# A change to a kernel

A Trainium2 kernel in Tile for eight cores. Each change is traced through the code before it is run; then its result is given, and at the end why.

## The inputs

From the reference program:

~~~python
kernel_name = 'mk_seq_postln_d1_jaxref_r8_803af0'
_drawn_inputs = setup_float32
def setup_float32(seed: int=0):
    np.random.seed(seed)
    _w = jnp.asarray
    def _L0_attn_setup():
        import jax, jax.numpy as jnp
        import numpy as np
        NUM_HEADS = 16
        HIDDEN = 128
        HEAD_DIM = HIDDEN // NUM_HEADS
        def _rope_cos_sin(S, head_dim):
            inv = 1.0 / 10000.0 ** (jnp.arange(0, head_dim, 2, dtype=jnp.float32) / head_dim)
            t = jnp.arange(S, dtype=jnp.float32)
            ang = jnp.outer(t, inv)
            return (jnp.cos(ang), jnp.sin(ang))
        def _apply_rope(x, cos, sin):
            B, S, nh, hd = x.shape
            xr = x[..., 0::2]
            xi = x[..., 1::2]
            c = cos[None, :, None, :]
            s = sin[None, :, None, :]
            or_ = xr * c - xi * s
            oi_ = xr * s + xi * c
            return jnp.stack([or_, oi_], axis=-1).reshape(B, S, nh, hd)
        key = jax.random.key(0)
        k1, k2, k3, k4, k5 = jax.random.split(key, 5)
        std = 1.0 / np.sqrt(HIDDEN)
        return {'x': jax.random.normal(k1, (2, 256, HIDDEN), dtype=jnp.float32), 'wq': jax.random.normal(k2, (HIDDEN, HIDDEN), dtype=jnp.float32) * std, 'wk': jax.random.normal(k3, (HIDDEN, HIDDEN), dtype=jnp.float32) * std, 'wv': jax.random.normal(k4, (HIDDEN, HIDDEN), dtype=jnp.float32) * std, 'wo': jax.random.normal(k5, (HIDDEN, HIDDEN), dtype=jnp.float32) * std}
    _L0_attn_in = _L0_attn_setup()
    def _L0_ffn_setup():
        import jax, jax.numpy as jnp
        import numpy as np
        key = jax.random.key(0)
        kx, kw = jax.random.split(key)
        x = jax.random.normal(kx, (32, 512, 128), dtype=jnp.float32)
        weight = jax.random.normal(kw, (128, 128), dtype=jnp.float32) * 0.01
        return {'x': x, 'weight': weight}
    _L0_ffn_in = _L0_ffn_setup()
    _d = {'L0_attn_x': _L0_attn_in['x'], 'L0_attn_wq': _L0_attn_in['wq'], 'L0_attn_wk': _L0_attn_in['wk'], 'L0_attn_wv': _L0_attn_in['wv'], 'L0_attn_wo': _L0_attn_in['wo'], 'L0_ffn_weight': _L0_ffn_in['weight']}
    _x0 = _d['L0_attn_x']
    _d['L0_attn_x'] = jax.random.normal(jax.random.fold_in(jax.random.key(0), 1), (16, 512, 128), dtype=_x0.dtype)
    del _x0
    return _d
def setup_float32(seed=0):
    import zlib
    import numpy as np
    out = dict(_drawn_inputs(seed))
    spreads = {}
    factors = {}
    for name, (base, spread) in spreads.items():
        noise = np.random.default_rng([zlib.crc32(name.encode()), seed]).standard_normal(out[name].shape)
        drawn = base * np.exp(spread * noise) if base else spread * noise
        out[name] = jnp.asarray(drawn.astype(out[name].dtype))
    for name, factor in factors.items():
        out[name] = (out[name] * factor).astype(out[name].dtype)
    return out
def setup_inputs():
    return {k: jnp.asarray(v).astype(jnp.bfloat16) for k, v in setup_float32(0).items()}
~~~

## The kernel

This version passes the check below.

~~~python
from contextlib import ExitStack
import ml_dtypes
import numpy as np
import concourse.bass as bass
from concourse import mybir
F32 = mybir.dt.float32
BF16 = mybir.dt.bfloat16
I32 = mybir.dt.int32
ALU = mybir.AluOpType
ACTF = mybir.ActivationFunctionType
AX = mybir.AxisListType
ENG = mybir.EngineType
S = 512
H = 128
NH = 16
HD = 8
EPS = 1e-5
GRP = 3
EARLY = (2, 2, 2, 2)
SHORT = 38
BLOCKS = [(0, 0, 256), (0, 256, 256), (1, 0, 256), (1, 256, 128), (1, 384, 96), (1, 480, 32)]
LAST = len(BLOCKS) - 1
NP = 16
LIMIT = 70.0
def input_shard_spec():
    return {"L0_attn_x": (("core_a", "core_b", "hbm"), None, None)}
def _consts():
    o = np.arange(128)
    inv = 1.0 / 10000.0 ** (np.arange(0, HD, 2, dtype=np.float32) / HD)
    ang = np.outer(inv[(o % HD) // 2], np.arange(S, dtype=np.float32))
    cos = np.cos(ang)
    sin = np.sin(ang) * np.where(o % 2 == 0, -1.0, 1.0)[:, None]
    kmask = np.zeros((128, 4), np.float32)
    hsum = np.zeros((128, NH), np.float32)
    for r in range(128):
        kmask[r, (r % 32) // 8] = 1.0
        hsum[r, r // 8] = 1.0
    bf = lambda v: np.ascontiguousarray(np.concatenate(v, axis=1).astype(ml_dtypes.bfloat16))
    return bf([cos[:, :256], sin[:, :256], kmask, hsum]), bf([cos[:, 256:], sin[:, 256:]])
def kernel(tc, ins, outs):
    nc = tc.nc
    x, wq, wk, wv, wo, wf = (ins[k] for k in ("L0_attn_x", "L0_attn_wq", "L0_attn_wk", "L0_attn_wv", "L0_attn_wo", "L0_ffn_weight"))
    out = outs[0]
    c0, c1 = _consts()
    c0_d = nc.inline_tensor(c0, "cst_0")
    c1_d = nc.inline_tensor(c1, "cst_1")
    scale = float(1.0 / np.sqrt(HD))
    with ExitStack() as es:
        cst = es.enter_context(tc.sbuf_pool(name="cst", bufs=1))
        work = es.enter_context(tc.sbuf_pool(name="work", bufs=2))
        pp = es.enter_context(tc.sbuf_pool(name="pp", bufs=NP))
        es.enter_context(tc.manual_schedule(engines={ENG.PE, ENG.Activation, ENG.DVE, ENG.SP, ENG.Pool}))
        c0_t = cst.tile([128, c0.shape[1]], BF16, name="c0_t")
        c1_t = cst.tile([128, c1.shape[1]], BF16, name="c1_t")
        w_t = {n: cst.tile([128, 128], BF16, name=f"w_{n}") for n in ("q", "k", "v", "o", "f")}
        x_t = cst.tile([128, 2, 4, H], BF16, name="x_t")
        nc.sync.dma_start(out=x_t[:, 0], in_=x[0].rearrange("(p t) h -> p t h", t=4))
        nc.sync.dma_start(out=w_t["k"][:], in_=wk[:, :])
        nc.sync.dma_start(out=w_t["q"][:], in_=wq[:, :])
        nc.sync.dma_start(out=c0_t[:], in_=c0_d[:, :])
        nc.sync.dma_start(out=c1_t[:], in_=c1_d[:, :])
        nc.sync.dma_start(out=x_t[:, 1], in_=x[1].rearrange("(p t) h -> p t h", t=4))
        nc.sync.dma_start(out=w_t["v"][:], in_=wv[:, :])
        nc.sync.dma_start(out=w_t["o"][:], in_=wo[:, :])
        nc.sync.dma_start(out=w_t["f"][:], in_=wf[:, :])
        tabs = [[c0_t[:, 0:256], c0_t[:, 256:512]], [c1_t[:, 0:256], c1_t[:, 256:512]]]
        kmask = c0_t[:, 512:516]
        hsum = c0_t[:, 516:532]
        ident_t = cst.tile([128, 128], BF16, name="ident_t")
        swap_t = cst.tile([128, 128], BF16, name="swap_t")
        ones_t = cst.tile([128, 128], BF16, name="ones_t")
        nhalf = cst.tile([128, 2], F32, name="nhalf")
        eps2 = cst.tile([128, 1], F32, name="eps2")
        slow = cst.tile([128, 256], mybir.dt.int16, name="slow")
        vpad = cst.tile([128, 2, 4, NH, 32], BF16, name="vpad")
        zero = cst.tile([128, 256], BF16, name="zero")
        ident, swap = ident_t[:], swap_t[:]
        one_t = cst.tile([128, 1], BF16, name="one_t")
        nc.vector.memset(one_t[:], 1.0)
        nc.vector.memset(ones_t[:], 1.0)
        nc.gpsimd.affine_select(out=ident_t[:], in_=ones_t[:], compare_op=ALU.is_equal, fill=0.0, base=0, pattern=[[-1, 128]], channel_multiplier=1)
        nc.scalar.preload_act_table_set("natural_log_exp_and_others")
        iv = ident_t[:].rearrange("p (i two) -> p i two", two=2)
        sv = swap_t[:].rearrange("p (i two) -> p i two", two=2)
        nc.vector.tensor_copy(out=sv[:, :, 0], in_=iv[:, :, 1])
        nc.vector.tensor_copy(out=sv[:, :, 1], in_=iv[:, :, 0])
        nc.gpsimd.memset(nhalf[:], -0.5)
        nc.gpsimd.memset(eps2[:], EPS * EPS)
        every = [cst.tile([min(128, qn), qn * 1024 // min(128, qn)], BF16, name=f"every{i}") for i, (_, _, qn) in enumerate(BLOCKS)]
        cc = es.enter_context(tc.collective(replica_groups=[list(range(8))], shared_outs=[e[:] for e in every], sems=len(BLOCKS)))
        vp = vpad[:].rearrange("p b k (g i) c -> p (b k) g i c", i=2)
        def ready_vpad(b):
            nc.gpsimd.memset(vpad[:, b], 0.0)
            nc.gpsimd.memset(vp[:, 4 * b:4 * b + 4, :, 0, 16:17], 1.0)
            nc.gpsimd.memset(vp[:, 4 * b:4 * b + 4, :, 1, 24:25], 1.0)
        ready_vpad(0)
        wT = cst.tile([128, 5, 128], BF16, name="wT")
        wT0 = cst.tile([128, 2, 128], BF16, name="wT0")
        nc.vector.memset(wT0[:], 0.0)
        xT = cst.tile([128, 2, S], BF16, name="xT")
        q_t = cst.tile([128, 2, S], BF16, name="q_t")
        k_t = cst.tile([128, 2, S], BF16, name="k_t")
        kz = cst.tile([128, 4, 2, S], BF16, name="kz")
        sq = cst.tile([128, 2, 2, S], BF16, name="sq")
        def mask(b, sl, a):
            nc.vector.tensor_scalar(kz[:, a, b, sl], k_t[:, b, sl], kmask[:, a:a + 1], None, ALU.mult)
        h0, h1, full = slice(0, 256), slice(256, 512), slice(0, 512)
        pools = ExitStack()
        pstb = pools.enter_context(tc.psum_pool(name="pstb", bufs=1, side="right"))
        with ExitStack() as first:
            pst = first.enter_context(tc.psum_pool(name="pst", bufs=1))
            wp = [pst.tile([128, 2, 128], BF16, name=f"wp{i}") for i in range(2)]
            pj = {i: (pst if i == 2 else pstb).tile([128, 256], F32, name=f"pj{i}") for i in (2, 3, 0, 1)}
            xh0 = [pstb.tile([128, 2, 64], BF16, name=f"xh{i}") for i in range(2)]
            def busy(n, i=2):
                nc.tensor.matmul(pj[i][:, 0:n], lhsT=one_t[:].to_broadcast([128, 128]), rhs=one_t[:].to_broadcast([128, n]), start=True, stop=True, skip_group_check=True)
            for n in [256] * 9 + [128]:
                busy(n)
            def xT_dst(hf):
                return xT[:, 0, 256 * hf:256 * hf + 256].rearrange("h (p t) -> h t p", t=4)
            def w_pair(n, w):
                for m, idn in enumerate((ident, swap)):
                    nc.tensor.transpose(wp[n][:, m], w_t[w][:], idn)
            def proj(i, w):
                nc.tensor.matmul(pj[i][:], lhsT=w, rhs=xT[:, 0, h0], start=True, stop=True)
            for t in range(4):
                nc.tensor.transpose(xh0[t // 2][:, t % 2], x_t[0:64, 0, t], ident_t[0:64, 0:64])
            w_pair(0, "k")
            nc.vector.tensor_copy(out=xT_dst(0)[:, 0:2], in_=xh0[0][:])
            nc.scalar.copy(out=xT_dst(0)[:, 2:4], in_=xh0[1][:])
            nc.vector.tensor_copy(out=wT0[:].rearrange("h m (j c) -> h m j c", j=4)[:, :, :, 0:8], in_=wp[0][:].rearrange("h m (j c) -> h m j c", j=4)[:, :, :, 0:8])
            w_pair(1, "q")
            busy(240, 3)
            proj(1, wT0[:, 1])
            proj(0, wT0[:, 0])
            nc.vector.tensor_copy(out=wT[:, 2:4], in_=wp[1][:])
            proj(3, wT[:, 3])
            proj(2, wT[:, 2])
            nc.vector.tensor_copy(out=wT[:, 0:2], in_=wp[0][:])
            ev = work.tile([128, 3, 2, 256], BF16, name="ev")
            ta = work.tile([128, 3, 256], BF16, name="ta")
            tb = work.tile([128, 3, 256], BF16, name="tb")
            nc.scalar.copy(out=ev[:, 0, 0], in_=pj[0][:])
            nc.scalar.copy(out=ev[:, 1, 0], in_=pj[2][:])
            nc.vector.tensor_mul(tb[:, 0], pj[1][:], tabs[0][1])
            nc.vector.tensor_mul(tb[:, 1], pj[3][:], tabs[0][1])
            nc.vector.tensor_mul(ta[:, 0], ev[:, 0, 0], tabs[0][0])
            nc.vector.tensor_mul(ta[:, 1], ev[:, 1, 0], tabs[0][0])
            nc.vector.tensor_add(kz[:, 0, 0, h0], ta[:, 0], tb[:, 0])
            nc.vector.tensor_add(q_t[:, 0, h0], ta[:, 1], tb[:, 1])
            for t in range(4):
                nc.tensor.transpose(xh0[t // 2][:, t % 2], x_t[64:128, 0, t], ident_t[64:128, 64:128])
            nc.scalar.copy(out=xT_dst(1)[:, 0:2], in_=xh0[0][:])
            nc.scalar.copy(out=xT_dst(1)[:, 2:4], in_=xh0[1][:])
            proj(0, wT[:, 0])
            proj(1, wT[:, 1])
            nc.scalar.copy(out=ev[:, 2, 0], in_=pj[0][:])
            nc.scalar.copy(out=ev[:, 2, 1], in_=pj[1][:])
            nc.vector.tensor_mul(ta[:, 2], ev[:, 2, 0], tabs[0][0])
            nc.vector.tensor_mul(tb[:, 2], ev[:, 2, 1], tabs[0][1])
            nc.vector.tensor_add(k_t[:, 0, h0], ta[:, 2], tb[:, 2])
            mask(0, h0, 1)
        ready_vpad(1)
        nc.gpsimd.memset(zero[:], 0.0)
        nc.gpsimd.memset(slow[:], 0)
        ps0 = es.enter_context(tc.psum_pool(name="ps0", bufs=1))
        pools.close()
        ps1 = es.enter_context(tc.psum_pool(name="ps1", bufs=1))
        pacc = es.enter_context(tc.psum_pool(name="pacc", bufs=1))
        pm = es.enter_context(tc.psum_pool(name="pm", bufs=1))
        def rope_half(dst, n, b, hf, bank):
            sl = (h0, h1)[hf]
            pa = bank([128, 2, 256], F32)
            for m in range(2):
                nc.tensor.matmul(pa[:, m], lhsT=wT[:, n + m], rhs=xT[:, b, sl], start=True, stop=True, skip_group_check=True)
            t1 = work.tile([128, 2, 256], BF16, name="t1")
            for m in range(2):
                nc.vector.tensor_mul(t1[:, m], pa[:, m], tabs[hf][m])
            nc.vector.tensor_add(dst[:, b, sl], t1[:, 0], t1[:, 1])
        def square(eng, n, b):
            src = (q_t, k_t)[n]
            eng.tensor_tensor(out=sq[:, n, b], in0=src[:, b], in1=src[:, b], op=ALU.mult)
        def wv_t(bank):
            t = bank([128, 1024], BF16)
            nc.tensor.transpose(t[:, 0:128], w_t["v"][:], ident)
            nc.vector.tensor_copy(out=wT[:, 4], in_=t[:, 0:128])
        def x1_t(bank):
            t = bank([128, 1024], BF16)
            for i in range(4):
                nc.tensor.transpose(t[:, i * 128:(i + 1) * 128], x_t[:, 1, i], ident)
            nc.vector.tensor_copy(out=xT[:, 1].rearrange("h (p t) -> h t p", t=4), in_=t[:, 0:512].rearrange("h (t p) -> h t p", t=4))
        def vproj(b, bank):
            pv = bank([128, S], F32)
            for kt in range(4):
                nc.tensor.matmul(pv[:, kt * 128:(kt + 1) * 128], lhsT=xT[:, b, kt * 128:(kt + 1) * 128], rhs=wT[:, 4], start=True, stop=True, skip_group_check=True)
            for i in range(2):
                src = pv[:].rearrange("p (g i d) -> p g i d", i=2, d=8)[:, :, i]
                dst = vpad[:, b].rearrange("p k (g i) c -> p (k g) i c", i=2)[:, :, i, 8 * i:8 * i + 8]
                nc.vector.tensor_copy(out=dst, in_=src)
        r1 = cst.tile([128, 2, 128], BF16, name="r1")
        r2 = cst.tile([128, 2, 128], BF16, name="r2")
        mT = cst.tile([128, 128], BF16, name="mT")
        wop = cst.tile([128, 2, 4, 32], BF16, name="wop")
        mm = cst.tile([128, 128], BF16, name="mm")
        cen = cst.tile([128, 128], BF16, name="cen")
        def ffn_a():
            s1 = work.tile([128, 128], BF16, name="s1")
            s2 = work.tile([128, 128], BF16, name="s2")
            nc.gpsimd.tensor_single_scalar(s1[:], w_t["f"][:], 0.0, ALU.is_gt)
            nc.gpsimd.tensor_single_scalar(s2[:], w_t["f"][:], 0.0, ALU.is_lt)
            nc.gpsimd.tensor_tensor(out=s1[:], in0=s1[:], in1=s2[:], op=ALU.subtract)
            nc.gpsimd.memset(wop[:], 0.0)
            nc.gpsimd.tensor_copy(out=wop[:, :, :, 0:16], in_=w_t["o"][:].rearrange("h (j p c) -> h p j c", p=2, c=16))
            nc.gpsimd.tensor_tensor(out=mT[:], in0=s1[:], in1=ident, op=ALU.add)
        def ffn_b(bank):
            nc.gpsimd.tensor_scalar(cen[:], ident, -1.0 / 128.0, None, ALU.add)
            nc.gpsimd.tensor_scalar(r1[:, 1], ident, -1.0 / 128.0, float(np.sqrt(EPS)), ALU.add, ALU.mult)
            pt = bank([128, S], F32)
            nc.tensor.matmul(pt[:, 0:128], lhsT=mT[:], rhs=cen[:], start=True, stop=True)
            nc.vector.tensor_copy(out=mm[:], in_=pt[:, 0:128])
        def ffn_c(bank):
            pg = bank([128, S], F32)
            nc.tensor.matmul(pg[:, 0:128], lhsT=cen[:], rhs=mm[:], start=True, stop=True)
            nc.vector.tensor_copy(out=r1[:, 0], in_=pg[:, 0:128])
        def ffn_d(bank):
            ph = bank([128, S], F32)
            nc.tensor.matmul(ph[:, 0:256], lhsT=w_t["o"][:], rhs=r1[:].rearrange("p a c -> p (a c)"), start=True, stop=True)
            nc.vector.tensor_copy(out=r2[:].rearrange("p a c -> p (a c)"), in_=ph[:, 0:256])
        gst = {}
        def guard_a(bank):
            pn = bank([128, 2, 8, NH], F32)
            for n in range(2):
                for t in range(8):
                    nc.tensor.matmul(pn[:, n, t], lhsT=sq[:, n, t // 4, (t % 4) * 128:(t % 4 + 1) * 128], rhs=hsum, start=True, stop=True, skip_group_check=True)
            nm = work.tile([128, 2, NH], BF16, name="nm")
            nc.vector.tensor_reduce(out=nm[:], in_=pn[:].rearrange("p n t h -> p n h t"), axis=AX.X, op=ALU.max)
            gst["nm"] = nm
        def guard_b(bank):
            pt = bank([128, 2, 128], BF16)
            for n in range(2):
                nc.tensor.transpose(pt[0:NH, n], gst["nm"][:, n], ident)
            m2 = work.tile([128, 2], F32, name="m2")
            nc.vector.tensor_reduce(out=m2[0:NH], in_=pt[0:NH], axis=AX.X, op=ALU.max)
            m1 = work.tile([128, 1], F32, name="m1")
            big = work.tile([128, 1], BF16, name="big")
            nc.vector.tensor_tensor(out=m1[0:NH], in0=m2[0:NH, 0:1], in1=m2[0:NH, 1:2], op=ALU.mult)
            nc.vector.tensor_scalar(m1[0:NH], m1[0:NH], (LIMIT / scale) ** 2, None, ALU.is_le)
            nc.vector.tensor_scalar(big[0:NH], m1[0:NH], -1.0, 1.0, ALU.mult, ALU.add)
            gst["big"] = big
        flag = cst.tile([1, 1], I32, name="flag")
        def guard_c(bank):
            pf = bank([128, S], F32)
            nc.tensor.matmul(pf[0:1, 0:1], lhsT=gst["big"][0:NH], rhs=ones_t[0:NH, 0:1], start=True, stop=True)
            nc.vector.tensor_copy(out=flag[:], in_=pf[0:1, 0:1])
        def slow_softmax():
            onT_slow = cst.tile([128, 2, 2 * S], BF16, name="onT_slow")
            woT = cst.tile([128, 2, 128], BF16, name="sl_woT")
            qs = cst.tile([128, 128], BF16, name="sl_q")
            kr = cst.tile([128, S], BF16, name="sl_kr")
            km = cst.tile([128, 1], F32, name="sl_km")
            vs = cst.tile([128, 4, 4, 16], BF16, name="sl_v")
            pq = cst.tile([128, S], BF16, name="sl_p")
            pqT = cst.tile([128, 4, 128], BF16, name="sl_pT")
            mx = cst.tile([128, 1], F32, name="sl_m")
            sm = cst.tile([128, 1], F32, name="sl_s")
            o64 = cst.tile([128, 4, 16], BF16, name="sl_o64")
            on = cst.tile([128, 128], BF16, name="sl_on")
            nc.vector.memset(onT_slow[:], 0.0)
            osl = onT_slow[:].rearrange("p n s -> p (n s)")
            va = vpad[:].rearrange("p b k (j a) c -> p b k j a c", a=4)
            with tc.For_i(0, 4, 1) as a, tc.For_i(0, 8, 1) as bt:
                b = bt // 4
                nc.vector.tensor_copy(out=qs[:], in_=q_t[:].rearrange("p b s -> p (b s)")[:, bass.ds(bt * 128, 128)])
                nc.vector.tensor_copy(out=km[:], in_=kmask[:, bass.ds(a, 1)])
                nc.vector.tensor_copy(out=kr[:], in_=k_t[:].rearrange("p b s -> p (b s)")[:, bass.ds(b * 512, 512)])
                nc.vector.tensor_scalar(kr[:], kr[:], km[:], None, ALU.mult)
                nc.vector.tensor_copy(out=vs[:], in_=va[:, bass.ds(b, 1), :, :, bass.ds(a, 1), 0:16].rearrange("p n k j m c -> p (n k) (j m) c"))
                for j in range(4):
                    rows = slice(32 * j, 32 * j + 32)
                    sp = pm.tile([128, 512], F32, name="sl_sp", tag="M")
                    nc.tensor.matmul(sp[:], lhsT=qs[rows, :], rhs=kr[rows], start=True, stop=True)
                    nc.vector.tensor_reduce(out=mx[:], in_=sp[:], axis=AX.X, op=ALU.max)
                    nc.vector.tensor_scalar(mx[:], mx[:], -scale, None, ALU.mult)
                    nc.scalar.activation(pq[:], sp[:], ACTF.Exp, bias=mx[:], scale=scale, accum_out=sm[:])
                    pt = pm.tile([128, 4, 128], BF16, name="sl_pt", tag="M")
                    for kt in range(4):
                        nc.tensor.transpose(pt[:, kt], pq[:, kt * 128:(kt + 1) * 128], ident)
                    nc.vector.tensor_copy(out=pqT[:], in_=pt[:])
                    av = pm.tile([128, 16], F32, name="sl_av", tag="M")
                    for kt in range(4):
                        nc.tensor.matmul(av[:], lhsT=pqT[:, kt], rhs=vs[:, kt, j], start=kt == 0, stop=kt == 3)
                    nc.vector.reciprocal(sm[:], sm[:])
                    nc.vector.tensor_scalar(o64[:, j], av[:], sm[:], None, ALU.mult)
                nc.vector.memset(on[:], 0.0)
                nc.vector.tensor_copy(out=on[:].rearrange("p (j c) -> p j c", j=4)[:, :, 0:16], in_=o64[:])
                pt = pm.tile([128, 1024], BF16, name="sl_ot", tag="M")
                nc.tensor.transpose(pt[:, 0:128], on[:], ident)
                ot = osl[:, bass.ds((a // 2) * 1024 + bt * 128, 128)]
                nc.vector.tensor_tensor(out=ot, in0=ot, in1=pt[:, 0:128], op=ALU.add)
            for p in range(2):
                pt = pm.tile([128, 1024], BF16, name="sl_wo", tag="M")
                nc.tensor.transpose(pt[:, 0:128], wop[:, p].rearrange("h j c -> h (j c)"), ident)
                nc.vector.tensor_copy(out=woT[:, p], in_=pt[:, 0:128])
            with tc.For_i(0, 2, 1) as b:
                ph = pm.tile([128, 512], F32, name="sl_h", tag="M")
                for p in range(2):
                    nc.vector.tensor_copy(out=kr[:], in_=osl[:, bass.ds(p * 1024 + b * 512, 512)])
                    nc.tensor.matmul(ph[:], lhsT=woT[:, p], rhs=kr[:], start=p == 0, stop=p == 1)
                xb = xT[:].rearrange("p b s -> p (b s)")[:, bass.ds(b * 512, 512)]
                nc.vector.tensor_tensor(out=xb, in0=xb, in1=ph[:], op=ALU.add)
            nc.vector.memset(slow[:], -1)
            nc.vector.memset(q_t[:], 0.0)
            for b in range(2):
                for i in range(2):
                    nc.vector.memset(vpad[:, b].rearrange("p k (g i) c -> p (k g) i c", i=2)[:, :, i, 8 * i:8 * i + 8], 0.0)
        def guard():
            fv = nc.values_load(flag[0:1, 0:1], min_val=0, max_val=NH)
            with tc.If(fv > 0):
                slow_softmax()
        groups = []
        steps = {}
        def emit(grp, width):
            for c, pieces in enumerate(grp):
                col = 0
                for key, a, j, kt, qs, n in pieces:
                    steps.setdefault(key, []).append((len(groups), c, col, a, j, kt, qs - BLOCKS[key[0]][1], n))
                    col += n
            groups.append((grp, width))
        seq = []
        for blk, (b, q0, qn) in enumerate(BLOCKS[:-2]):
            nk = 512 // qn
            order = [(a, kp) for kp in range(4 // nk) for a in range(4)] if blk == 0 else [(a, kp) for a in range(4) for kp in range(4 // nk)]
            for a, kp in order:
                for j in range(4):
                    seq.append([((blk, a, kp), a, j, nk * kp + h, q0, qn) for h in range(nk)])
        A, B = LAST - 1, LAST
        (b, qa, na), (_, qb, nb) = BLOCKS[A], BLOCKS[B]
        FIRST = 12
        def bank_a(a, j):
            return [((A, a, 0), a, j, kt, qa, na) for kt in range(4)]
        def bank_b(j):
            return [((B, 0 if 4 * a + kt < FIRST else 1, 0), a, j, kt, qb, nb) for a in range(4) for kt in range(4)]
        for a in range(4):
            seq.insert(len(seq) - 16 + 4 * a + EARLY[a], bank_a(a, 3) + bank_b(3)[4 * a:4 * a + 4])
        while seq:
            n = 2 if len(groups) == SHORT else GRP
            emit(seq[:n], 512)
            seq = seq[n:]
        for a in range(4):
            emit([bank_a(a, j) for j in range(3)], 4 * na)
        emit([bank_b(j)[:FIRST] for j in range(3)], nb * FIRST)
        emit([bank_b(j)[FIRST:] for j in range(3)], nb * (16 - FIRST))
        G = len(groups)
        quads = sorted(steps)
        done_at = {key: max(t[0] for t in steps[key]) for key in quads}
        ptiles = {}
        acc = {}
        def scores(g):
            sp = (ps0, ps1)[g % 2].tile([128, GRP, 512], F32, name="sp", tag="S")
            p = pp.tile([128, GRP, 512], BF16, name="p", tag="P")
            ptiles[g] = p
            grp, width = groups[g]
            for h in range(16):
                for c, pieces in enumerate(grp):
                    if h >= len(pieces):
                        continue
                    key, a, j, kt, q0, n = pieces[h]
                    b = BLOCKS[key[0]][0]
                    col = sum(t[-1] for t in pieces[:h])
                    rows = slice(32 * j, 32 * j + 32)
                    nc.tensor.matmul(sp[:, c, col:col + n], lhsT=kz[rows, a, b, kt * 128:(kt + 1) * 128], rhs=q_t[rows, b, q0:q0 + n], start=True, stop=True, skip_group_check=True)
            n = len(grp)
            nc.scalar.activation(p[:, 0:n, 0:width], sp[:, 0:n, 0:width], ACTF.Exp, scale=scale)
        def av(key):
            blk = key[0]
            b, q0, qn = BLOCKS[blk]
            if blk not in acc:
                acc[blk] = (pm if blk == LAST else pacc).tile([128, 2 * qn], F32, name="acc", tag="M" if blk == LAST else "A")[:]
            for g, c, col, a, j, kt, q, n in sorted(steps[key], key=lambda t: (t[3], t[5], t[4])):
                dst = acc[blk].rearrange("p (a q) -> p a q", a=2)[32 * j:32 * j + 32, a // 2]
                pt = ptiles[g][:, c, col:col + n]
                vt = vpad[:, b, kt, 4 * j + a]
                flags = dict(start=a % 2 == 0 and kt == 0, stop=a % 2 == 1 and kt == 3, skip_group_check=True, tile_position=(0, 32 * j))
                if blk == LAST:
                    nc.tensor.matmul(dst, lhsT=pt, rhs=vt, **flags)
                else:
                    nc.tensor.matmul(dst[:, q:q + n], lhsT=vt, rhs=pt, **flags)
        class Norm:
            def __init__(self, blk, name, transposed=False):
                self.n = n = BLOCKS[blk][2] // 32
                self.acc = acc[blk].rearrange("p (a q) -> p a q", a=2)
                if transposed:
                    self.tt = self.acc.unsqueeze(2)
                else:
                    self.tt = work.tile([128, 2, n, 32], F32, name=f"tt{name}")[:]
                self.rec = work.tile([128, 2, n, 2], F32, name=f"rec{name}")
                self.pad = work.tile([128, n, 32], BF16, name=f"pad{name}")
                self.onT = work.tile([128, 32 * n], BF16, name=f"onT{name}")
            def t1(self, ps_):
                nc.vector.transpose(out=self.tt[:, ps_].rearrange("p a n c -> p (a n c)"), in_=self.acc[:, ps_].rearrange("p a q -> p (a q)"))
            def inv(self, ps_):
                nc.vector.reciprocal(self.rec[:, ps_], self.tt[:, ps_, :, 16:32:8])
            def mul(self, p):
                nc.vector.tensor_mul(
                    self.pad[:, :, 16 * p:16 * p + 16].rearrange("p n (i d) -> p n i d", i=2),
                    self.tt[:, p, :, 0:16].rearrange("p n (i d) -> p n i d", i=2),
                    self.rec[:, p].unsqueeze(3).to_broadcast([128, self.n, 2, 8]),
                )
            def t2(self):
                nc.vector.transpose(out=self.onT[:], in_=self.pad[:].rearrange("p n c -> p (n c)"))
        both = slice(0, 2)
        def send(k, res):
            b, q0, qn = BLOCKS[k]
            recv = cc.sems[k]
            ev = every[k][:]
            inc = cc.remote_dma_broadcast_einops(ev, res, remote_sem=recv, repeat="R (a t) f -> S (R a) (t f)", sizes={"t": 8})
            cc.wait_inc(recv, inc, acquire=[ev])
            ov = out.rearrange("(r b) s h -> b r s h", b=2)[b][:, q0:q0 + qn].rearrange("r (a t) h -> r a (t h)", a=ev.shape[0] // 8)
            nc.sync.dma_start(out=ov, in_=ev)
        def post_stages(blk):
            b, q0, qn = BLOCKS[blk]
            T = qn // 128
            tk = {}
            nm = Norm(blk, str(qn))
            onT = nm.onT
            nm.t1(both)
            def s_b():
                assert guard_done[0]
                nm.inv(both)
                nm.mul(0)
                nm.mul(1)
                nm.t2()
                if blk < 2:
                    nc.vector.copy_predicated(onT[:], slow[:], zero[:])
            def s_e(t):
                if t == 0:
                    tk["u"] = pm.tile([128, T, 2, 128], F32, name="u", tag="M")
                    tk["st6"] = work.tile([128, T, 6], F32, name="st6")
                    tk["mv"] = work.tile([128, T, 2], F32, name="mv")
                u, st6, mv = tk["u"], tk["st6"], tk["mv"]
                o2 = u[:, t].rearrange("p a c -> p (a c)")
                nc.tensor.matmul(o2, lhsT=xT[:, b, q0 + t:q0 + qn:T], rhs=r1[:].rearrange("p a c -> p (a c)"), start=True, stop=False, skip_group_check=True)
                nc.tensor.matmul(o2, lhsT=onT[:, t::T], rhs=r2[:].rearrange("p a c -> p (a c)"), start=False, stop=True, skip_group_check=True)
                nc.vector.bn_stats(st6[:, t], o2)
                nc.vector.bn_aggr(mv[:, t], st6[:, t])
                if t < T - 1:
                    return
                vv = work.tile([128, T], F32, name="vv")
                rs = work.tile([128, T], F32, name="rs")
                uc = work.tile([128, T, 128], F32, name="uc")
                nc.vector.tensor_copy(out=uc[:], in_=u[:, :, 0])
                nc.vector.tensor_scalar(vv[:], mv[:, :, 1], 2.0, EPS * EPS, ALU.mult, ALU.add)
                nc.gpsimd.tensor_tensor(out=rs[:], in0=vv[:], in1=nhalf[:, 0:T], op=ALU.pow)
                tk["rs"] = rs
                tk["uc"] = uc
            def s_f():
                uc, rs = tk["uc"], tk["rs"]
                res = cst.tile([128, T, 128], BF16, name=f"res{blk}")
                for t in range(T):
                    nc.vector.tensor_scalar(res[:, t], uc[:, t], rs[:, t:t + 1], None, ALU.mult)
                send(blk, res[:].rearrange("p t c -> p (t c)"))
            st = [(0, (0.75 if blk < 2 else 0.45) + 0.5 * T, 0, 0, 0, s_b)]
            for t in range(T):
                st.append((0.43, 0.5 if t < T - 1 else 0.7 + 0.2 * T, 0, t == 0, t == T - 1, lambda t=t: s_e(t)))
            st.append((0, 0.2 * T, 0, 0, 0, s_f))
            return st
        us = {}
        def early(k):
            b, q0, qn = BLOCKS[k]
            if k == LAST:
                us[k] = (ps0, ps1)[G % 2].tile([128, GRP, 512], F32, name="ul1", tag="S")[0:qn, 0, 0:256]
            else:
                us[k] = pacc.tile([128, 256], F32, name="ul0", tag="A")[0:qn]
            nc.tensor.matmul(us[k], lhsT=xT[:, b, q0:q0 + qn], rhs=r1[:].rearrange("p a c -> p (a c)"), start=True, stop=False, skip_group_check=True)
        def proj(k, nm):
            nc.tensor.matmul(us[k], lhsT=nm.onT[:], rhs=r2[:].rearrange("p a c -> p (a c)"), start=False, stop=True, skip_group_check=True)
        def finish(k):
            u, n = us[k], BLOCKS[k][2]
            usq = work.tile([n, 256], BF16, name=f"usq{k}")
            var = work.tile([n, 1], F32, name=f"varl{k}")
            ln = work.tile([n, 1], F32, name=f"lnl{k}")
            rs = work.tile([n, 1], F32, name=f"rsl{k}")
            nc.scalar.activation(usq[:], u, ACTF.Square, scale=float(np.sqrt(1.0 / 128.0)), accum_out=var[:])
            nc.scalar.activation(ln[:], var[:], ACTF.Ln, bias=eps2[0:n])
            nc.scalar.activation(rs[:], ln[:], ACTF.Exp, scale=-0.5)
            res = cst.tile([n, 128], BF16, name=f"resl{k}")
            if k == LAST:
                nc.scalar.activation(res[:], u[:, 0:128], ACTF.Copy, scale=rs[:])
            else:
                nc.vector.tensor_scalar(res[:], u[:, 0:128], rs[:], None, ALU.mult)
            send(k, res[:])
        def pool_mask(hf):
            for a in range(4):
                sl = (h0, h1)[hf]
                nc.gpsimd.tensor_scalar(kz[:, a, 1, sl], k_t[:, 1, sl], kmask[:, a:a + 1], None, ALU.mult)
        def bank_m(shape, dt):
            return pm.tile(shape, dt, name="bm", tag="M")
        def bank_a(shape, dt):
            return pacc.tile(shape, dt, name="ba", tag="A")
        def many(f, *fs):
            def run(bank):
                f(bank)
                for g in fs:
                    g()
            return run
        def rope(*a):
            return lambda bank: rope_half(*a, bank)
        def masks(*ms):
            return lambda: [mask(*m) for m in ms]
        def sqr(eng, n, b):
            return lambda: square(eng, n, b)
        setup = [
            (0.427, 0.70, 0.40, 0, 2, many(rope(k_t, 0, 0, 1), masks((0, h0, 2)))),
            (0.427, 0.65, 0.40, 0, 4, many(x1_t, masks((0, h0, 3), (0, h1, 0)))),
            (0.11, 0.15, 0.20, 0, 5, many(wv_t, ffn_a, masks((0, h1, 1)), sqr(nc.gpsimd, 1, 0))),
            (0.427, 0.70, 0.40, 0, 7, many(rope(k_t, 0, 1, 0), masks((0, h1, 2)))),
            (0.427, 0.70, 0.40, 0, 8, many(rope(k_t, 0, 1, 1), sqr(nc.gpsimd, 1, 1), masks((0, h1, 3)))),
            (0.427, 0.70, 0.20, 0, 20, rope(q_t, 2, 1, 0)),
            (0.427, 0.70, 0.20, 0, 20, many(rope(q_t, 2, 1, 1), sqr(nc.gpsimd, 0, 1))),
            (0.427, 0.70, 0.53, 0, 9, many(rope(q_t, 2, 0, 1), sqr(nc.vector, 0, 0))),
            (0.427, 0.70, 0, 0, 20, lambda bank: vproj(0, bank)),
            (0.427, 0.70, 0, 0, 20, lambda bank: vproj(1, bank)),
            (0.43, 0.40, 0, 0, 20, guard_a),
            (0.11, 0.25, 0, 0, 20, ffn_b),
            (0.213, 0.40, 0.55, 0, 20, guard_b),
            (0.11, 0.15, 0, 0, 20, ffn_c),
            (0.03, 0.10, 0, 1, 20, many(guard_c, lambda: pool_mask(0), lambda: pool_mask(1))),
            (0.427, 0.65, 0, 0, 20, ffn_d),
        ]
        AV_ROOM = 0.3
        TWO = 10
        GC = 14
        need = {i: (t[3], t[4]) for i, t in enumerate(setup)}
        setup = [(pe, d1, d2, 1, 1, f) for pe, d1, d2, _, _, f in setup]
        todo = list(quads)
        clk = {"pe": 0.0, "dve": 0.0, "m": 0.0, "a": 0.0, "acc": 0.0}
        end = {-2: 0.0, -1: 0.0}
        chains = [[0.0, list(setup)]]
        guard_at = [None]
        guard_done = [False]
        mode = [""]
        def pe_cost(kind, base):
            return base + (0.109 if mode[0] != kind else 0.0)
        def which(chain):
            n = len(need) - len(chain[1])
            if chain is chains[0] and n < TWO and clk["a"] < clk["m"]:
                return "a"
            return "m"
        def run_stage(chain):
            setting = chain is chains[0]
            n = len(need) - len(chain[1])
            k = which(chain)
            pe, d1, d2, use, free, f = chain[1].pop(0)
            if pe:
                clk["pe"] = max(clk["pe"], chain[0], clk[k] if use else 0.0) + pe_cost("F", pe)
                mode[0] = "F"
            if setting:
                f(bank_a if k == "a" else bank_m)
            else:
                f()
            clk["dve"] = max(clk["dve"], clk["pe"] + 0.2 if pe else chain[0]) + d1
            if use:
                clk[k] = 1e9
            if free:
                clk[k] = clk["dve"] + 0.1
            clk["dve"] += d2
            if setting:
                chain[0] = 0.0
                if n == TWO - 1:
                    clk["acc"] = clk["dve"] + 0.2
                if n == GC:
                    guard_at[0] = clk["dve"] + 0.4
                elif n + 1 in need and need[n + 1][0]:
                    chain[0] = clk["dve"] + 0.2
            else:
                chain[0] = clk["dve"] + 0.2
                nxt = chain[1][0] if chain[1] else None
                if nxt and not nxt[0]:
                    chain[0] += 0.8
        nA = []
        def after_av(key):
            blk = key[0]
            if blk == LAST - 1 and key[1] == 1:
                nA.append(Norm(blk, "A"))
                nA[0].t1(slice(0, 1))
                nA[0].inv(slice(0, 1))
                nA[0].mul(0)
            if blk < LAST - 1 and quads[quads.index(key) + 1][0] != blk:
                clk["dve"] = max(clk["dve"], clk["pe"] + 0.2) + 0.7
                clk["acc"] = clk["dve"] + 0.2
                chains.append([clk["dve"] + 0.25, post_stages(blk)])
        def s_cost(g):
            return {512: 0.427, 384: 0.32}.get(groups[g][1], 0.25)
        TAIL = 3
        def av_ready(g):
            if len(todo) <= TAIL or len(need) - len(chains[0][1]) < TWO:
                return False
            blk, a, kp = todo[0]
            if a == 0 and clk["acc"] > clk["pe"]:
                return False
            return done_at[todo[0]] <= g - 2 and (blk < 2 or guard_done[0])
        by_hand = {G - 4: ["post", (A, 0, 0)], G - 3: [(A, 1, 0), "post"], G - 2: [(A, 3, 0)], G - 1: []}
        for g in range(G):
            while chains[0][1] and need[len(need) - len(chains[0][1])][1] <= g:
                run_stage(chains[0])
            clk["pe"] = max(clk["pe"], end[g - 2] + 0.1) + pe_cost("S", s_cost(g))
            mode[0] = "S"
            scores(g)
            end[g] = max(end[g - 1], clk["pe"] + 0.2) + 0.051 + len(groups[g][0]) * groups[g][1] / 1200.0
            limit = end[g] - 0.32 - (s_cost(g + 1) if g + 1 < G else 0.0)
            if not guard_done[0] and guard_at[0] is not None and guard_at[0] <= clk["pe"] + 0.1:
                guard()
                guard_done[0] = True
                clk["pe"] += 1.0
                end[g] += 0.3
                continue
            if g in by_hand:
                for what in by_hand[g]:
                    if what == "post":
                        chains[-1][1].pop(0)[5]()
                    else:
                        while todo[0] <= what:
                            q = todo.pop(0)
                            av(q)
                            after_av(q)
                continue
            while True:
                done = False
                for chain in chains[:1] + chains[:0:-1]:
                    if not chain[1]:
                        continue
                    pe, d1, d2, use, free, f = chain[1][0]
                    if chain[0] <= clk["pe"] + 0.05 and (not use or clk[which(chain)] <= clk["pe"] + 0.05) and (pe == 0 or clk["pe"] + pe_cost("F", pe) <= limit + (0 if chain is chains[0] else 0.03)):
                        run_stage(chain)
                        done = True
                        break
                if done:
                    continue
                cost = pe_cost("A", 0.427 if not todo or todo[0][0] < A else 0.32)
                if av_ready(g) and clk["pe"] + cost <= limit - (AV_ROOM if g < 36 else 0.0):
                    q = todo.pop(0)
                    clk["pe"] += cost
                    mode[0] = "A"
                    av(q)
                    after_av(q)
                    continue
                break
        assert guard_done[0]
        nA = nA[0]
        p1 = slice(1, 2)
        nA.t1(p1)
        nA.inv(p1)
        nA.mul(1)
        early(A)
        for q in todo:
            av(q)
        nA.t2()
        nB = Norm(B, "B", transposed=True)
        nB.inv(both)
        nB.mul(0)
        nB.mul(1)
        chains[-1][1].pop(0)[5]()
        assert len(todo) == 2 and not any(chain[1] for chain in chains)
        nB.t2()
        proj(A, nA)
        early(B)
        proj(B, nB)
        finish(A)
        finish(B)
~~~

## The check

Each version is built for the chip and then run in the instruction-level simulator with its race detector on. The run must end, and the outputs must be finite and agree with the reference within bounds. A version can fail by a data race, a semaphore race, a deadlock, NaN or inf, wrong values, a read of memory that it has not written, or a refusal by the build. The simulator fills memory that was never written with NaN and refuses most reads of bytes that still belong to an earlier tile. Tile gives a tile its slot at its first write; tiles of one tag take their slots in the order in which the code first writes them, while other ready work may be reordered; a deadlock over slots is found when the kernel is built. The race detector takes semaphore waits and drains, with what follows from them, as order. Queue order serves between TensorE's matmuls and transposes, except in the row-tile case below; on another engine it does not order a compute instruction's write after an earlier compute instruction's read, whatever the distance. It also counts as data races, when nothing orders them, two engines on one PSUM bank and 32-partition quadrant, reads included; two matmuls from different row tiles of one tiling mode into one bank and quadrant; and two Pool instructions in which different Q7 cores both read or both write the same 16 partitions, the cores being counted from each operand's start partition. A wait on an engine's compute instruction covers its earlier compute instructions. Most reads of SBUF or PSUM bytes last written under another tensor's name are refused, padding included.

## Change 1, to the kernel above

~~~diff
--- before.py
+++ after.py
@@ -375,7 +375,7 @@
             blk = key[0]
             b, q0, qn = BLOCKS[blk]
             if blk not in acc:
-                acc[blk] = (pm if blk == LAST else pacc).tile([128, 2 * qn], F32, name="acc", tag="M" if blk == LAST else "A")[:]
+                acc[blk] = pacc.tile([128, 2 * qn], F32, name="acc", tag="A")[:]
             for g, c, col, a, j, kt, q, n in sorted(steps[key], key=lambda t: (t[3], t[5], t[4])):
                 dst = acc[blk].rearrange("p (a q) -> p a q", a=2)[32 * j:32 * j + 32, a // 2]
                 pt = ptiles[g][:, c, col:col + n]
@@ -432,14 +432,16 @@
                 nm.t2()
                 if blk < 2:
                     nc.vector.copy_predicated(onT[:], slow[:], zero[:])
-            def s_e(t):
+            def s_x(t):
                 if t == 0:
                     tk["u"] = pm.tile([128, T, 2, 128], F32, name="u", tag="M")
                     tk["st6"] = work.tile([128, T, 6], F32, name="st6")
                     tk["mv"] = work.tile([128, T, 2], F32, name="mv")
+                o2 = tk["u"][:, t].rearrange("p a c -> p (a c)")
+                nc.tensor.matmul(o2, lhsT=xT[:, b, q0 + t:q0 + qn:T], rhs=r1[:].rearrange("p a c -> p (a c)"), start=True, stop=False, skip_group_check=True)
+            def s_e(t):
                 u, st6, mv = tk["u"], tk["st6"], tk["mv"]
                 o2 = u[:, t].rearrange("p a c -> p (a c)")
-                nc.tensor.matmul(o2, lhsT=xT[:, b, q0 + t:q0 + qn:T], rhs=r1[:].rearrange("p a c -> p (a c)"), start=True, stop=False, skip_group_check=True)
                 nc.tensor.matmul(o2, lhsT=onT[:, t::T], rhs=r2[:].rearrange("p a c -> p (a c)"), start=False, stop=True, skip_group_check=True)
                 nc.vector.bn_stats(st6[:, t], o2)
                 nc.vector.bn_aggr(mv[:, t], st6[:, t])
@@ -460,8 +462,13 @@
                     nc.vector.tensor_scalar(res[:, t], uc[:, t], rs[:, t:t + 1], None, ALU.mult)
                 send(blk, res[:].rearrange("p t c -> p (t c)"))
             st = [(0, (0.75 if blk < 2 else 0.45) + 0.5 * T, 0, 0, 0, s_b)]
+            if T == 1:
+                return [s_b, lambda: s_x(0), lambda: s_e(0), s_f]
+            def s_xe(t):
+                s_x(t)
+                s_e(t)
             for t in range(T):
-                st.append((0.43, 0.5 if t < T - 1 else 0.7 + 0.2 * T, 0, t == 0, t == T - 1, lambda t=t: s_e(t)))
+                st.append((0.43, 0.5 if t < T - 1 else 0.7 + 0.2 * T, 0, t == 0, t == T - 1, lambda t=t: s_xe(t)))
             st.append((0, 0.2 * T, 0, 0, 0, s_f))
             return st
         us = {}
@@ -470,7 +477,7 @@
             if k == LAST:
                 us[k] = (ps0, ps1)[G % 2].tile([128, GRP, 512], F32, name="ul1", tag="S")[0:qn, 0, 0:256]
             else:
-                us[k] = pacc.tile([128, 256], F32, name="ul0", tag="A")[0:qn]
+                us[k] = pm.tile([128, 256], F32, name="ul0", tag="M")[0:qn]
             nc.tensor.matmul(us[k], lhsT=xT[:, b, q0:q0 + qn], rhs=r1[:].rearrange("p a c -> p (a c)"), start=True, stop=False, skip_group_check=True)
         def proj(k, nm):
             nc.tensor.matmul(us[k], lhsT=nm.onT[:], rhs=r2[:].rearrange("p a c -> p (a c)"), start=False, stop=True, skip_group_check=True)
@@ -578,6 +585,7 @@
                 if nxt and not nxt[0]:
                     chain[0] += 0.8
         nA = []
+        late = []
         def after_av(key):
             blk = key[0]
             if blk == LAST - 1 and key[1] == 1:
@@ -585,7 +593,9 @@
                 nA[0].t1(slice(0, 1))
                 nA[0].inv(slice(0, 1))
                 nA[0].mul(0)
-            if blk < LAST - 1 and quads[quads.index(key) + 1][0] != blk:
+            if blk == LAST - 2 and key == (blk, 3, 0):
+                late.extend(post_stages(blk))
+            elif blk < LAST - 2 and quads[quads.index(key) + 1][0] != blk:
                 clk["dve"] = max(clk["dve"], clk["pe"] + 0.2) + 0.7
                 clk["acc"] = clk["dve"] + 0.2
                 chains.append([clk["dve"] + 0.25, post_stages(blk)])
@@ -599,7 +609,7 @@
             if a == 0 and clk["acc"] > clk["pe"]:
                 return False
             return done_at[todo[0]] <= g - 2 and (blk < 2 or guard_done[0])
-        by_hand = {G - 4: ["post", (A, 0, 0)], G - 3: [(A, 1, 0), "post"], G - 2: [(A, 3, 0)], G - 1: []}
+        by_hand = {G - 4: ["post", (A, 0, 0)], G - 3: [(A, 1, 0), "post"], G - 2: ["post", (A, 3, 0)], G - 1: []}
         for g in range(G):
             while chains[0][1] and need[len(need) - len(chains[0][1])][1] <= g:
                 run_stage(chains[0])
@@ -617,7 +627,7 @@
             if g in by_hand:
                 for what in by_hand[g]:
                     if what == "post":
-                        chains[-1][1].pop(0)[5]()
+                        late.pop(0)()
                     else:
                         while todo[0] <= what:
                             q = todo.pop(0)
@@ -659,8 +669,8 @@
         nB.inv(both)
         nB.mul(0)
         nB.mul(1)
-        chains[-1][1].pop(0)[5]()
-        assert len(todo) == 2 and not any(chain[1] for chain in chains)
+        late.pop(0)()
+        assert len(todo) == 2 and not late and not any(chain[1] for chain in chains)
         nB.t2()
         proj(A, nA)
         early(B)
~~~

### Trace

1. The diff, hunk by hunk.
 - `av`: the accumulator of block 5 (`LAST`) moves from pool `pm` tag "M" to `pacc` tag "A".
 - `post_stages`: `s_e(t)` splits into `s_x(t)` (tile allocation and the `r1` matmul, `start=True`) and `s_e(t)` (the `r2` matmul, statistics, copy).
 - The end of `post_stages`: for T == 1 a plain list of four callables is returned; otherwise `s_xe` calls both halves.
 - `early`: `ul0` of block 4 moves from `pacc` "A" to `pm` "M".
 - `after_av`: block 3 fills a list `late` rather than a chain, without touching `clk`.
 - `by_hand` and tail: pops come from `late`, with one more "post" at G - 2.

2. Is `late` filled before its first pop, at G - 4? Block 3 is (1,256,128): `nk = 512 // 128 = 4`, so its keys are (3,0,0) to (3,3,0), and `key == (blk, 3, 0)` is the last. The four A groups and two B groups are G-6 to G-1, so block 3 ends by G-7 and `done_at[...] <= g - 2` allows it at G-5. The old code needed its block 3 chain whole at G-4: it popped three stages by hand (`s_b`, `s_e`, `s_f`) and then asserted that all chains were empty. Had (3,3,0) come only inside G-4's own entry, the old code would have failed. Nothing before (3,3,0) changes in the clock model, so the key is still done by G-5.

3. Does the missing `clk["acc"]` and `clk["dve"]` update alter later choices? After (3,3,0) the next key is (4,0,0), with `done_at` = G-6. `av_ready` needs g >= G-4 for it, and from G-4 on `if g in by_hand` ends the trip with `continue`. So the stale `clk["acc"]` cannot release it early. A leftover stage of block 2 at G-5 is tested against its own `chain[0]`, `clk["pe"]` and `clk["m"]`, none of which the dropped lines set. The schedule holds.

4. Pops: G-4 takes `s_b`, G-3 takes `lambda: s_x(0)` after (4,0,0) and (4,1,0), G-2 takes `lambda: s_e(0)` before (4,2,0) and (4,3,0), and the tail takes `s_f`. That is four pops of four entries, each without arguments. `todo` is then (5,0,0) and (5,1,0), so `len(todo) == 2 and not late` holds. For blocks 0 to 2, T = 2, the tuples keep six fields and `s_xe(t)` issues the old instruction order: `r1` matmul, `r2` matmul, then DVE.

5. Is the split group of `u` for block 3 still sound? At G-3 `start=True, stop=False` clears the bits of the M bank and overwrites 256 columns. At G-2 `start=False, stop=True` adds. Between them PE runs `scores(G-2)` into `ps0`/`ps1`; (4,2,0) and (4,3,0) come after `s_e`. By the Trainium skill's page on PSUM, a second `first_mm` harms an open group only in the same bank and quadrant, and none of these writes the M bank. `onT` is written by `nm.t2()` in `s_b` at G-4, earlier on DVE, before the matmul that reads it. `st6` and `mv` get a `tile()` call earlier but still their first write in `s_e`, after which nothing new shares those tags.

6. Tag "M" order at the end: `u` of block 2, `u` of block 3 (G-3), then `ul0` at `early(A)`. `pm` has one buffer, so `ul0` must wait for `bn_stats(st6[:, t], o2)` and `tensor_copy(out=uc[:], in_=u[:, :, 0])`, both DVE and both emitted at G-2. `s_f` reads only `uc` and `rs`, in SBUF, so its late position does not hold the slot. Could it cycle? The DVE reads wait for the `r2` matmul, which precedes `early(A)` on PE. PE's `early(A)` waits for DVE work placed ahead of `nA.t1(p1)`. The direction is single; no deadlock.

7. Tag "A" order at the end: acc 3, acc 4, acc 5. Acc 4 is last read by `nA.t1(p1)`; `inv` and `mul` read `self.tt`, an SBUF tile for nA. `nA.t1(p1)` is emitted after (4,3,0) and before `for q in todo: av(q)`. The first write of acc 5 thus waits on a DVE instruction that itself waits only on PE work of G-2. The order of first writes also agrees with the code: no other "A" tile appears after acc 4, since `ul0` left. Had `ul0` stayed it would have stood between them and been held until `finish(A)`; it did not stay.

8. Does acc 5 contain anything unwritten? For block 5 the output of each matmul is 32 rows by 32 columns at `32j`, with `a // 2` choosing the half. Over j 0..3 and a 0..3 all 128 partitions and 64 columns are written. `FIRST = 12` puts a = 0..2 in the first key and a = 3 in the second; sorting by (a, kt, j) finishes half 0 before the `start` of a = 2 clears the bits, so no open sum is lost. `nB` reads `acc` directly through `unsqueeze(2)`: columns 0:16 and 16, 24, inside the written range.

9. Bank conflicts in the tail. Nothing writes the A bank after `av` of block 5; `nB.inv` and `nB.mul` read it on DVE after those matmuls. PE meanwhile writes `proj(A)` into the M bank and `early(B)` into an S bank. Does anything read M during `proj(A)`? The DVE reads of `u` ended before `early(A)`. `finish(A)` then has ScalarE `Square` over `u` and DVE `tensor_scalar` on the same bank, but the latter needs `rs`, which follows Square, Ln and Exp. That chain orders the two engines.

10. The accumulation of `ul0`: `early(A)` starts it, `proj(A)` ends it, and the M bank has no other matmul between them; block 5's matmuls, whose `start` flags could have cleared bits, now go to the A bank. The rows 0:96 are written and only `u` rows 0:96 are read. `ul0` is [128,256] F32, 1 KiB, and acc 5 is 256 bytes per partition; each fits its one-bank slot, and ps0, ps1, pacc and pm still make 3+3+1+1 = 8 banks.

11. Transmission: `send` for block 3 is called in `s_f`, still before `finish(A)` and `finish(B)`, with the same `cc.sems[k]` and the same `every[k]`. No semaphore use changes. `uc` and `rs` are written before `s_f` in program order, `rs` on Pool from `vv` in `s_e`.

12. The two pool moves are an exchange: each tile takes a slot whose last reader sits earlier and independent of it. The riskiest access is the first write of `ul0` in the M bank, closed by the `uc` copy at G-2; next is acc 5 over acc 4, closed by `nA.t1(p1)` standing ahead of `for q in todo`. No step leaves an open fault, so the forecast is that the version passes.

Verdict before the run: it passes the check (chance of passing: 92 in 100).

### Result

The version passed the check.

## Why change 1 passed

A near version read memory that it had not written, or went out of bounds:

~~~text
concourse.bass_interp.WorkerFailure: Worker process crashed during simulation: 2 (exit code 1), 3 (exit code 1), 4 (exit code 1), 6 (exit code 1), 7 (exit code 1), 8 (exit code 1)
Worker 2 raised RuntimeError: Attempt to read data for psum tensor acc_1176 (id: 82) accessed memory that's potentially conflicting with
- acc_975 (line 378, id: 72)
(The other workers' errors are in this exception's `raised`, and on stderr.)
~~~

From that version to this one:

~~~diff
--- before.py
+++ after.py
@@ -594,5 +594,5 @@
                 nA[0].inv(slice(0, 1))
                 nA[0].mul(0)
-            if blk == LAST - 2 and key == quads[-9]:
+            if blk == LAST - 2 and key == (blk, 3, 0):
                 late.extend(post_stages(blk))
             elif blk < LAST - 2 and quads[quads.index(key) + 1][0] != blk:
~~~

The easiest place to break it is the trigger for `late.extend(post_stages(blk))`. That call does more than build a list: `nm.t1(both)` stands in the body of `post_stages`, so the DVE transpose of both accumulator halves is issued at once. Half `a // 2` = 1 is written only by a = 2 and 3, so the call is legal only after key (3, 3, 0). `key == (blk, 3, 0)` ensures that.

Sorted `quads` ends with block 3's four keys, block 4's four and block 5's two, so `quads[-9]` is (3, 1, 0). In the near version the transpose therefore came before the matmuls of a = 2 and 3, and half 1 of block 3's accumulator still held bytes of an earlier `acc` in the same "A" slot. The message says this of `acc_1176` and `acc_975`. It does not name the reading instruction, but the trigger is the only differing line and `nm.t1(both)` is the only read of block 3's `acc` (`inv` and `mul` read the SBUF tile `self.tt`), so it is this transpose. The deciding rule is the check's: most reads of bytes last written under another tensor's name are refused, this DVE transpose's included.

The exchange of slots holds too. `ul0` follows the `uc` copy, and block 5's `acc` follows `nA.t1(p1)`.

On a chip. No chip run of this version is shown, and a pass in the simulator leaves that open.

The trace in hindsight. Steps 6 and 7 decide the slot exchange. Step 2 has the key that matters, (3,3,0) as block 3's last, but asks only whether `late` is filled before its pops; no step notes that `nm.t1(both)` is issued inside the `post_stages` call, so the risk shown by the near version is closed only by accident. Step 3 is incomplete at "none of which the dropped lines set": they set none of them directly, but `run_stage` sets `chain[0] = clk["dve"] + 0.2`, and a dropped line raised `clk["dve"]`, so a later block 2 stage could become ready earlier, and "The schedule holds" does not follow from that reason alone. The pass, with `not any(chain[1] for chain in chains)`, settles that no stage was left over. It also settles the doubts on slot cycles and the split group in the simulator.

To carry over. When the trigger of a deferred stage list moves, check which instructions the list's builder issues at once, and that every accumulator half they read has been written under that tile's name by then.
